# A change to a kernel

A Trainium2 kernel in Tile. Each change is traced through the code before it is run; then its result is given, and at the end why.

## The inputs

From the reference program:

~~~python
kernel_name = 'mk_prb_d1_jaxref_r4_5d60d1'
~~~

The reference program's inputs, by name, type and shape:

~~~text
L0_attn_x: float32 [2, 4096, 512]
L0_attn_W_to_kv: float32 [128, 512]
L0_attn_W_compress: float32 [64, 128]
L0_attn_ln_gamma: float32 [64]
L0_attn_ln_beta: float32 [64]
L0_attn_W_q_comp: float32 [64, 64]
L0_attn_W_kv_comp: float32 [128, 64]
L0_attn_W_comp2lat: float32 [128, 64]
L0_attn_W_out_res: float32 [512, 128]
L0_attn_b_out_res: float32 [512]
L0_ffn_router_w: float32 [16, 512]
L0_ffn_gate_w: float32 [16, 512, 256]
L0_ffn_up_w: float32 [16, 512, 256]
L0_ffn_down_w: float32 [16, 256, 512]
L0_ffn_shared_gate_w: float32 [512, 512]
L0_ffn_shared_up_w: float32 [512, 512]
L0_ffn_shared_down_w: float32 [512, 512]
~~~

## The kernel

This version passes the check below. Parts that the changes do not touch are left out, as marked.

~~~python
from contextlib import ExitStack
import concourse.bass as bass
import concourse.tile as tile
from concourse import mybir
from concourse.masks import make_identity
from concourse._compat import with_exitstack
F32 = mybir.dt.float32
I32 = mybir.dt.int32
U32 = mybir.dt.uint32
AF = mybir.ActivationFunctionType
ALU = mybir.AluOpType
AX = mybir.AxisListType
# ... lines 13 to 15 left out
ORDERED = {mybir.EngineType.PE, mybir.EngineType.DVE, mybir.EngineType.Activation}
P = 128
NB, T, D = 2, 4096, 512
NTOK = NB * T
NT = NTOK // P
NG = NTOK // 512
GPB = T // 512
NPR = T // 256
NPA = 7
DC = 64
NE, FE, FS = 16, 256, 512
TOPK = 2
EPS = 1e-5
NEG = -1e30
SCALE = 1.0 / 8.0
SB = 256
NPF = -(-(NTOK * TOPK - NE * (SB - 1)) // SB)
NBLK = (NTOK * TOPK + NE * (P - 1)) // P
NSG = NBLK - 2 * NPF
NU = NPF + NSG
NSLOT = NBLK * P
WBUFS = 3
GBUFS = 6
@with_exitstack
def tile_mla_then_moe(
    ctx: ExitStack,
    tc: tile.TileContext,
    x: bass.AP,
    W_to_kv: bass.AP,
    W_compress: bass.AP,
    ln_gamma: bass.AP,
    ln_beta: bass.AP,
    W_q_comp: bass.AP,
    W_kv_comp: bass.AP,
    W_comp2lat: bass.AP,
    W_out_res: bass.AP,
    b_out_res: bass.AP,
    router_w: bass.AP,
    gate_w: bass.AP,
    up_w: bass.AP,
    down_w: bass.AP,
    shared_gate_w: bass.AP,
    shared_up_w: bass.AP,
    shared_down_w: bass.AP,
    rope: bass.AP,
    out: bass.AP,
):
    nc = tc.nc
# ... lines 64 to 70 stand in the diff
    def psA(name):
        return ps.tile([P, 2, 512], F32, tag="A", name=name)
    def psB(name):
        return ps.tile([P, 512], F32, tag="B", name=name)
    def psO(name, second=False):
        return ps.tile([P, 512], F32, tag="T" if second else "O", name=name, bufs=1)
    keep = ctx.enter_context(tc.tile_pool(name="keep", bufs=1))
    def kept(shape, dtype, name):
        return keep.tile(shape, dtype, tag=name, name=name)
    ident = kept([P, P], F32, "ident")
    make_identity(nc, ident)
    eps_t = kept([P, 1], F32, "eps_t")
    G.memset(eps_t, EPS)
    mask = kept([P, 512], F32, "mask")
    G.memset(mask, 0.0)
    G.affine_select(out=mask[:, 384:512], in_=mask[:, 384:512], compare_op=ALU.is_ge, fill=NEG,
                    base=0, pattern=[[-1, P]], channel_multiplier=1)
    qT = [kept([P, 512], F32, f"qT{h}") for h in range(GPB)]
    kT = [kept([P, 512], F32, f"kT{h}") for h in range(GPB)]
# ... lines 90 to 106 stand in the diff
    G.memset(tri, 1.0)
    G.affine_select(out=tri, in_=tri, compare_op=ALU.is_gt, fill=0.0, base=0,
                    pattern=[[1, P]], channel_multiplier=-1)
# ... lines 110 to 116 stand in the diff
        gam = pw.tile([P, 1], F32, name="gam")
        bet = pw.tile([P, 1], F32, name="bet")
        RC = pw.tile([P, 4, NE + DC], F32, name="RC")
        Wqk = pw.tile([P, P], F32, name="Wqk")
        Wqk_r = pw.tile([P, P], F32, name="Wqk_r")
        WvT = pw.tile([P, DC], F32, name="WvT")
        b_bc = pw.tile([P, D], F32, name="b_bc")
        Wg = pw.tile([P, 4, FS], F32, name="Wg")
        Wu = pw.tile([P, 4, FS], F32, name="Wu")
        Wd = pw.tile([P, 4, D], F32, name="Wd")
        with tc.tile_pool(name="pro", bufs=1) as pro:
            rw = pro.tile([NE, D], F32, name="rw")
            S.dma_start(out=rw, in_=router_w)
            wtk = pro.tile([P, D], F32, name="wtk")
            S.dma_start(out=wtk, in_=W_to_kv)
            wcm = pro.tile([DC, P], F32, name="wcm")
            S.dma_start(out=wcm, in_=W_compress)
            wqk = pro.tile([P, 2, DC], F32, name="wqk")
            wv = pro.tile([DC, 2, DC], F32, name="wv")
            wcl = pro.tile([P, 2, DC], F32, name="wcl")
            for u in range(2):
                S.dma_start(out=wqk[0:DC, u, :], in_=W_q_comp)
                S.dma_start(out=wqk[DC:P, u, :], in_=W_kv_comp[0:DC, :])
                S.dma_start(out=wv[:, u, :], in_=W_kv_comp[DC:P, :])
                S.dma_start(out=wcl[:, u, :], in_=W_comp2lat)
                S.dma_start(out=gam[u * DC:(u + 1) * DC, :], in_=ln_gamma.unsqueeze(1))
                S.dma_start(out=bet[u * DC:(u + 1) * DC, :], in_=ln_beta.unsqueeze(1))
# ... lines 144 to 166 left out
            V.tensor_copy(WvT, pt[:, P:P + DC])
            for h in (0, DC):
                V.tensor_scalar(Wqk_r[:, h:h + 32], Wqk[:, h + 32:h + 64], -1.0, None, ALU.mult)
                V.tensor_copy(Wqk_r[:, h + 32:h + 64], Wqk[:, h:h + 32])
            pt = psB("pt_wor")
            for c in range(4):
                tr(pt[:, c * P:(c + 1) * P], wor[:, c, :], ident)
            wsum = pro.tile([P, D], F32, name="wsum")
            V.tensor_tensor(wsum, pt, wtk, ALU.add)
            pt = psB("pt_wo")
            mm(out=pt, lhsT=wcl.rearrange("p u d -> p (u d)"), rhs=wsum, start=True, stop=True)
            V.tensor_copy(WO, pt)
        with tc.tile_pool(name="p1", bufs=2) as p1:
            def load_x(g):
                t = p1.tile([P, 4, D], F32, tag="x", name=f"x{g}")
# ... lines 182 to 185 left out
            def rstd_of(mv, n, name):
                r = p1.tile([P, n], F32, tag="rstd", name=name, bufs=4)
                S.activation(r, mv[:, :, 1], AF.Sqrt, bias=eps_t)
                V.reciprocal(r, r)
                return r
            def front(g, xt):
                st = p1.tile([P, 4, 6], F32, tag="st", name=f"st{g}")
                mv = p1.tile([P, 4, 2], F32, tag="mv", name=f"mv{g}")
                for i in range(4):
# ... lines 195 to 207 stand in the diff
                nonlocal run
                j = slice(g * 4, g * 4 + 4)
                idf = p1.tile([P, 4, TOPK], F32, tag="idf", name=f"idf{g}")
                V.tensor_copy(idf, idx8[:, :, 0:TOPK])
                for k in range(TOPK):
                    V.tensor_tensor(oh[k][:, j, :], iot[:, 0:NE].unsqueeze(1).to_broadcast([P, 4, NE]),
                                    idf[:, :, k:k + 1].to_broadcast([P, 4, NE]), ALU.is_equal)
                both = p1.tile([P, 4, NE], F32, tag="both", name=f"both{g}")
                G.tensor_tensor(both, oh[0][:, j, :], oh[1][:, j, :], ALU.add)
                pt = psB(f"prk{g}")
                for u, W in enumerate((tri, ones)):
                    mm(out=pt[:, u * 64:(u + 1) * 64], lhsT=W, rhs=both.rearrange("p i e -> p (i e)"),
                       start=True, stop=True)
                sl = p1.tile([P, 4, NE], F32, tag="sl", name=f"sl{g}")
                for i in range(4):
                    V.tensor_tensor(sl[:, i, :], pt[:, i * NE:(i + 1) * NE], run, ALU.add)
                    nxt = tb.tile([P, NE], F32, tag="run", name=f"run{g}_{i}", bufs=3)
                    V.tensor_tensor(nxt, pt[:, 64 + i * NE:64 + (i + 1) * NE], run, ALU.add)
                    run = nxt
                for k in range(TOPK):
                    t = p1.tile([P, 4, NE], F32, tag="rkt", name=f"rkt{g}_{k}")
                    G.tensor_tensor(t, oh[k][:, j, :], sl, ALU.mult)
                    V.tensor_reduce(rank[k][:, j], t, AX.X, ALU.add)
            def group(g, xt, xn, cn, ahead):
                xnT = p1.tile([P, 4, 512], F32, tag="xnT", name=f"xnT{g}", bufs=1)
                for c in range(4):
                    pt = psB(f"pt{g}_{c}")
                    for i in range(4):
                        tr(pt[:, i * P:(i + 1) * P], xn[:, i, c * P:(c + 1) * P], ident)
                    (S.copy if c % 2 else V.tensor_copy)(xnT[:, c, :], pt)
                plc = psO(f"plc{g}")
                lc = plc.rearrange("p (i f) -> p i f", f=P)
                for i in range(4):
# ... lines 241 to 247 stand in the diff
                mv = p1.tile([P, 4, 2], F32, tag="mv", name=f"mvc{g}")
                for i in range(4):
                    V.bn_stats(st[:, i, :], lc[:, i, NE:NE + DC])
                    V.bn_aggr(mv[:, i, :], st[:, i, :])
                r = rstd_of(mv, 4, f"rc{g}")
                b = g // GPB
                for i in range(4):
                    V.tensor_scalar(cn[:, i, b, :], lc[:, i, NE:NE + DC], mv[:, i, 0:1], r[:, i:i + 1],
                                    ALU.subtract, ALU.mult)
                top8 = p1.tile([P, 4, 8], F32, tag="top8", name=f"top8{g}")
                idx8 = p1.tile([P, 4, 8], U32, tag="idx8", name=f"idx8{g}")
# ... lines 259 to 266 stand in the diff
                    for u, W in enumerate((Wg, Wu)):
                        for c in range(4):
                            mm(out=gu[:, u, :], lhsT=W[:, c, f * P:(f + 1) * P], rhs=xnT[:, c, :],
                               start=(c == 0), stop=(c == 3))
                    sg = p1.tile([P, 512], F32, tag="sg", name=f"sg{g}_{f}")
                    S.activation(sg, gu[:, 0, :], AF.Silu)
                    V.tensor_tensor(hT[:, f, :], sg, gu[:, 1, :], ALU.mult)
                rank_of(g, idx8)
                ac = p1.tile([P, 4, D], F32, tag="ac", name=f"ac{g}", bufs=1)
                for i in range(4):
                    pd = psO(f"pd{g}_{i}", second=(i % 2 == 0))
                    for f in range(4):
                        mm(out=pd, lhsT=hT[:, f, i * P:(i + 1) * P], rhs=Wd[:, f, :],
                           start=(f == 0), stop=(f == 3))
                    V.tensor_tensor(ac[:, i, :], pd, xt[:, i, :], ALU.add)
                nc.sync.dma_start(
                    out=acc_d[g * 512:(g + 1) * 512, :].rearrange("(i p) d -> p i d", p=P), in_=ac
                )
                return nxt
            def project(h, cn):
                cs = p1.tile([P, 2, 512], F32, tag="cs", name=f"cs{h}")
                nc.sync.dma_start(out=cs, in_=rope[:, :, h * 512:(h + 1) * 512])
                pt = psB(f"ptc{h}")
                for i in range(4):
                    tr(pt[:, i * P:(i + 1) * P], cn[:, i].rearrange("p b d -> p (b d)"), ident)
                chT = p1.tile([P, 512], F32, tag="chT", name=f"chT{h}")
                V.tensor_scalar(chT, pt, gam, bet, ALU.mult, ALU.add)
                for w, dst in ((0, qT[h]), (DC, kT[h])):
                    qk = psA(f"qk{h}_{w}")
                    for u, W in enumerate((Wqk, Wqk_r)):
                        for b in range(NB):
                            e = slice(b * DC, (b + 1) * DC)
                            mm(out=qk[e, u, :], lhsT=W[e, w:w + DC], rhs=chT[e, :], start=True, stop=True)
                    ro = p1.tile([P, 2, 512], F32, tag="ro", name=f"ro{h}_{w}")
                    V.tensor_tensor(ro, qk, cs, ALU.mult)
                    G.tensor_tensor(dst, ro[:, 0, :], ro[:, 1, :], ALU.add)
                pv = psA(f"pv{h}")
                for i in range(4):
                    for b in range(NB):
                        e = slice(b * DC, (b + 1) * DC)
                        mm(out=pv[:, b, i * DC:(i + 1) * DC], lhsT=chT[e, i * P:(i + 1) * P],
                           rhs=WvT[e, :], start=True, stop=True)
                S.copy(vv[h].rearrange("p b i d -> p b (i d)"), pv[:, :, 0:4 * DC])
            seq = [b * GPB + h for h in range(GPB) for b in range(NB)]
# ... lines 311 to 313 left out
            for n, g in enumerate(seq):
# ... lines 315 to 318 left out
                    return (t, *front(seq[n + 1], t))
                if g < GPB:
                    cn = p1.tile([P, 4, NB, DC], F32, tag="cn", name=f"cn{g}")
                cur = group(g, *cur, cn, ahead)
                if g >= GPB:
                    project(g - GPB, cn)
    waiting = []
    def exps(n, upto=None):
# ... lines 327 to 333 stand in the diff
            qb = 2 * p + i
            n = (qb + 1) * P
            nch = (n + 511) // 512
            mx = at.tile([P, NB, 8], F32, tag="mx", name=f"mx{qb}", bufs=4)
            sm = at.tile([P, NB, 4], F32, tag="sm", name=f"sm{qb}", bufs=4)
            nb = at.tile([P, NB], F32, tag="nb", name=f"nb{qb}", bufs=4)
# ... lines 340 to 360 stand in the diff
                def piece(c, b, last):
                    w = min(1024, n - c * 1024)
                    E = rows[i][c][:, b, 0:w]
                    S.activation(E, E, AF.Exp, bias=nb[:, b:b + 1], accum_out=sm[:, b, c:c + 1])
                    if last:
                        r = rl[:, :, qb]
                        V.tensor_reduce(r, sm[:, :, 0:len(rows[i])], AX.X, ALU.add)
                        V.reciprocal(r, r)
                for c in range(len(rows[i])):
                    for b in range(NB):
                        last = c == len(rows[i]) - 1 and b == NB - 1
                        waiting.append(((p, c), lambda c=c, b=b, last=last: piece(c, b, last)))
# ... lines 373 to 379 stand in the diff
                for b in range(NB):
                    mm(out=oT[b * DC:(b + 1) * DC, q0:256], lhsT=vv[j // 4][:, b, j % 4, :],
                       rhs=eT[:, b, q0:], start=(j == 0), stop=(j == n - 1))
# ... lines 383 to 389 stand in the diff
            early = max(1, M - 2)
            for m in range(M):
                exps(0, (p, (2 * m + 1) // 8))
                eTs = []
                for u in range(2):
                    j = 2 * m + u
                    i0 = 1 if j == n - 1 else 0
                    pt = psB(f"et{p}_{j}")
                    for b in range(NB):
# ... lines 399 to 404 stand in the diff
                    eTs.append((j, (eT, i0 * P)))
                for f in more[len(more) * m // M:len(more) * (m + 1) // M]:
                    f()
                if m < early:
                    for f in steps[len(steps) * m // early:len(steps) * (m + 1) // early]:
                        f()
                exps(2)
                if late:
                    late.pop()()
# ... lines 414 to 499 stand in the diff
    def add_table(n):
        ol, oht = tabled[n]
        for i in range(4):
            mm(out=ptab[:, 0:NBLK], lhsT=ol[:, i, :], rhs=oht[:, i, :], start=(n == 0 and i == 0),
               stop=(n == fills - 1 and i == 3))
    def experts_of_units():
        fb = tb.tile([P, 1], F32, name="fb")
# ... lines 507 to 514 stand in the diff
        over = tb.tile([P, 1], F32, name="over")
        V.tensor_tensor(over, fb, ft2, ALU.is_ge)
        V.scalar_tensor_tensor(eu, over, -float(NE), eu, ALU.mult, ALU.add)
        V.tensor_scalar(eu, eu, float(NE - 1), None, ALU.min)
        pt = psB("pt_eu")
        tr(pt[0:1, 0:P], eu, ident)
        V.tensor_copy(eb, pt[0:1, 0:NU])
    units = []
    for n in range(NPF):
        units.append((n, [2 * n, 2 * n + 1]))
        if n < NSG:
            units.append((NPF + n, [2 * NPF + n]))
    flow = [(u, blk) for u, blks in units for blk in blks]
    steps2 = [flow[n:n + 2] for n in range(0, len(flow), 2)]
    weights = {}
    gathered = {}
    def fetch(u):
        e = nc.values_load(
            eb[0:1, u:u + 1], engines=[SP], min_val=0, max_val=NE - 1,
            skip_runtime_bounds_check_because="a count of at most 16 flags, held to 15 on the chip",
        )
        k = len(weights) % (WBUFS + 1)
        pool, bufs = (wx, WBUFS) if k < WBUFS else (ex, 1)
        wgu = pool.tile([P, 4, 2 * FE], F32, tag="wgu", name=f"wgu{u}", bufs=bufs)
        wdn = pool.tile([P, 2, D], F32, tag="wdn", name=f"wdn{u}", bufs=bufs)
        nc.sync.dma_start(
            out=wgu[:, :, 0:FE],
            in_=gate_w[bass.ds(e, 1), :, :].rearrange("e (c p) f -> p (e c) f", p=P))
        nc.sync.dma_start(
            out=wgu[:, :, FE:],
            in_=up_w[bass.ds(e, 1), :, :].rearrange("e (c p) f -> p (e c) f", p=P))
        nc.sync.dma_start(
            out=wdn,
            in_=down_w[bass.ds(e, 1), :, :].rearrange("e (c p) f -> p (e c) f", p=P))
        weights[u] = wgu, wdn
    def fetch_for(t, upto=NU):
        todo = steps2[t] if upto == NU else units[:upto]
        for u, _ in todo:
            if u not in weights:
# ... lines 554 to 589 stand in the diff
                x_n = gathered.pop(n)
                pt = psB(f"pxt{n}")
# ... lines 592 to 597 stand in the diff
            pg = psA(f"pg{t}")
            h = ex.tile([P, 2, FE], F32, tag="h", name=f"eh{t}")
            for v, (u, n) in enumerate(steps2[t]):
                for c in range(4):
                    mm(out=pg[:, v, :], lhsT=xt[:, v, c, :], rhs=weights[u][0][:, c, :],
                       start=(c == 0), stop=(c == 3))
            for v, (_, n) in enumerate(steps2[t]):
                sg = ex.tile([P, FE], F32, tag="sg", name=f"esg{n}")
                S.activation(sg, pg[:, v, 0:FE], AF.Silu)
                V.tensor_tensor(h[:, v, :], sg, pg[:, v, FE:], ALU.mult)
            acts[t] = h
        def h_T(t):
            h = acts[t]
            w = len(steps2[t])
# ... lines 612 to 616 left out
            hT = ex.tile([P, 4, P], F32, tag="ehT", name=f"ehT{t}")
            V.tensor_copy(hT[:, 0:2 * w].rearrange("p c t -> p (c t)"), pt[:, 0:w * FE])
            acts[t] = hT
        def down(t):
            hT = acts.pop(t)
            py = psA(f"py{t}")
            for v, (u, n) in enumerate(steps2[t]):
                for c in range(2):
                    mm(out=py[:, v, :], lhsT=hT[:, v * 2 + c, :], rhs=weights[u][1][:, c, :],
# ... lines 626 to 633 stand in the diff
            if t < len(steps2):
                fetch_for(min(t + 2, len(steps2) - 1))
# ... lines 636 to 724 stand in the diff
    'L0_attn_b_out_res', 'L0_ffn_router_w', 'L0_ffn_gate_w', 'L0_ffn_up_w', 'L0_ffn_down_w',
    'L0_ffn_shared_gate_w', 'L0_ffn_shared_up_w', 'L0_ffn_shared_down_w',
]
def _rope():
    import numpy as np
    inv = (np.float32(1.0) / np.float32(10000.0) ** (np.arange(0, DC, 2, dtype=np.float32) / np.float32(DC))).astype(np.float32)
    f = np.arange(T, dtype=np.float32)[None, :] * inv[:, None]
    c, s = np.cos(f), np.sin(f)
    return np.ascontiguousarray(np.stack([np.tile(c, (4, 1)), np.tile(s, (4, 1))], axis=1).astype(np.float32))
def kernel(**inputs):
    import numpy as np
    import concourse.bacc as bacc
    from concourse.bass_utils import run_bass_kernel_spmd as run
    nc = bacc.Bacc("TRN2", target_bir_lowering=False, num_devices=1)
    given = {name: np.ascontiguousarray(inputs[name]) for name in _INS}
    shape = given['L0_attn_x'].shape
    given['L0_attn_x'] = given['L0_attn_x'].reshape(NTOK, D)
    given['rope'] = _rope()
    arrays, args = {}, []
    for name, a in given.items():
        arrays[f"in_{name}_dram"] = a
        args.append(nc.dram_tensor(f"in_{name}_dram", a.shape, mybir.dt.from_np(a.dtype), kind="ExternalInput").ap())
    args.append(nc.dram_tensor("out_0_dram", (NTOK, D), F32, kind="ExternalOutput").ap())
    with tile.TileContext(nc) as tc:
        tile_mla_then_moe(tc, *args)
    r = run(nc, [arrays], core_ids=[0])
    return r.results[0]["out_0_dram"].reshape(shape)
~~~

## The check

Each version is built for the chip and then run in the instruction-level simulator with its race detector on. The run must end, and the outputs must be finite and agree with the reference within bounds. A version can fail by a data race, a semaphore race, a deadlock, NaN or inf, wrong values, a read of memory that it has not written, or a refusal by the build. The simulator fills memory that was never written with NaN and refuses most reads of bytes that still belong to an earlier tile. Tile gives a tile its slot at its first write; tiles of one tag take their slots in the order in which the code first writes them, while other ready work may be reordered; a deadlock over slots is found when the kernel is built.

## Change 1, to the kernel above

~~~diff
--- before.py
+++ after.py
@@ -64,7 +64,7 @@
     mm, tr = nc.tensor.matmul, nc.tensor.transpose
     V, S, G = nc.vector, nc.scalar, nc.gpsimd
     dram = ctx.enter_context(tc.tile_pool(name="dram", bufs=1, space=DRAM))
-    xn_d = dram.tile([NTOK, D], F32, name="xn_d")
+    xn_d = dram.tile([NTOK, D + TOPK], F32, name="xn_d")
     acc_d = dram.tile([NTOK, D], F32, name="acc_d")
     y_d = dram.tile([NSLOT, D], F32, name="y_d")
     ps = ctx.enter_context(tc.tile_pool(name="ps", bufs=2, space=PSUM))
@@ -90,17 +90,15 @@
     vv = [kept([P, NB, 4, DC], F32, f"vv{h}") for h in range(GPB)]
     WO = kept([P, D], F32, "WO")
     rl = kept([P, NB, 2 * NPR], F32, "rl")
-    w1 = kept([P, NT], F32, "w1")
-    w2 = kept([P, NT], F32, "w2")
     pos_all = kept([P, TOPK, NT], U32, "pos_all")
     pos = [pos_all[:, k] for k in range(TOPK)]
     table = kept([P, NBLK], U32, "table")
+    choice = kept([P, NBLK], F32, "choice")
     eb = kept([1, NU], I32, "eb")
     iot = kept([P, NBLK], F32, "iot")
     G.iota(iot, pattern=[[1, NBLK]], base=0, channel_multiplier=0, allow_small_or_imprecise_dtypes=True)
     at = ctx.enter_context(tc.tile_pool(name="at", bufs=2))
-    rt = tc.tile_pool(name="rt", bufs=1)
-    tb = rt.__enter__()
+    tb = ctx.enter_context(tc.tile_pool(name="rt", bufs=1))
     ones = tb.tile([P, P], F32, name="ones")
     G.memset(ones, 1.0)
     tri = tb.tile([P, P], F32, name="tri")
@@ -110,7 +108,6 @@
     oh = [tb.tile([P, NT, NE], F32, name=f"oh{k}") for k in range(TOPK)]
     ranks = tb.tile([P, TOPK, NT], F32, name="ranks")
     rank = [ranks[:, k] for k in range(TOPK)]
-    top2 = tb.tile([P, NT, TOPK], F32, name="top2")
     run = tb.tile([P, NE], F32, name="run0")
     G.memset(run, 0.0)
     with tc.tile_pool(name="p1w", bufs=1) as pw:
@@ -195,13 +192,10 @@
                     V.bn_stats(st[:, i, :], xt[:, i, :])
                     V.bn_aggr(mv[:, i, :], st[:, i, :])
                 r = rstd_of(mv, 4, f"rx{g}")
-                xn = p1.tile([P, 4, D], F32, tag="xn", name=f"xn{g}")
-                for i in range(4):
-                    V.tensor_scalar(xn[:, i, :], xt[:, i, :], mv[:, i, 0:1], r[:, i:i + 1],
+                xn = p1.tile([P, 4, D + TOPK], F32, tag="xn", name=f"xn{g}")
+                for i in range(4):
+                    V.tensor_scalar(xn[:, i, 0:D], xt[:, i, :], mv[:, i, 0:1], r[:, i:i + 1],
                                     ALU.subtract, ALU.mult)
-                nc.sync.dma_start(
-                    out=xn_d[g * 512:(g + 1) * 512, :].rearrange("(i p) d -> p i d", p=P), in_=xn
-                )
                 G.tensor_tensor(xt, xt, b_bc.unsqueeze(1).to_broadcast([P, 4, D]), ALU.add)
                 return (xn,)
             def rank_of(g, idx8):
@@ -241,7 +235,6 @@
                     for c in range(4):
                         mm(out=lc[:, i, 0:NE + DC], lhsT=xnT[:, c, i * P:(i + 1) * P], rhs=RC[:, c, :],
                            start=(c == 0), stop=(c == 3))
-                j0 = g * 4
                 lg = p1.tile([P, 4, NE], F32, tag="lg", name=f"lg{g}")
                 V.tensor_copy(lg, lc[:, :, 0:NE])
                 st = p1.tile([P, 4, 6], F32, tag="st", name=f"stc{g}")
@@ -259,8 +252,18 @@
                 for i in range(4):
                     V.max(out=top8[:, i, :], in_=lg[:, i, :])
                     V.max_index(out=idx8[:, i, :], in_max=top8[:, i, :], in_values=lg[:, i, :])
-                G.tensor_copy(top2[:, j0:j0 + 4, :], top8[:, :, 0:TOPK])
+                dl = p1.tile([P, 4, 1], F32, tag="dl", name=f"dl{g}")
+                V.tensor_tensor(dl, top8[:, :, 1:2], top8[:, :, 0:1], ALU.subtract)
+                S.activation(dl, dl, AF.Exp)
+                ww = p1.tile([P, 4, 1], F32, tag="ww", name=f"ww{g}")
+                V.tensor_scalar(ww, dl, 1.0, None, ALU.add)
+                V.reciprocal(ww, ww)
+                V.tensor_copy(xn[:, :, D:D + 1], ww)
+                V.tensor_tensor(xn[:, :, D + 1:D + 2], dl, ww, ALU.mult)
                 nxt = ahead()
+                nc.sync.dma_start(
+                    out=xn_d[g * 512:(g + 1) * 512, :].rearrange("(i p) d -> p i d", p=P), in_=xn
+                )
                 hT = p1.tile([P, 4, 512], F32, tag="hT", name=f"hT{g}", bufs=1)
                 for f in range(4):
                     gu = psA(f"gu{g}_{f}")
@@ -327,7 +330,10 @@
         while waiting and (n > 0 or (upto is not None and any(k <= upto for k, _ in waiting))):
             waiting.pop(0)[1]()
             n -= 1
-    def score_steps(ring, p):
+    def bank_pair(name):
+        t = psA(name)
+        return t[:, 0, :], t[:, 1, :]
+    def score_steps(E_tile, p, banks=bank_pair):
         rows = ([], [])
         steps = []
         for i in range(2):
@@ -340,21 +346,21 @@
             def chunk(c, i=i, qb=qb, n=n, nch=nch, mx=mx, sm=sm, nb=nb):
                 w = min(512, n - c * 512)
                 if c % 2 == 0:
-                    rows[i].append(ring.tile([P, NB, 1024], F32, tag="E", name=f"E{qb}_{c}"))
+                    rows[i].append(E_tile(p, f"E{qb}_{c}"))
                 E = rows[i][c // 2]
-                sc = psA(f"s{qb}_{c}")
+                sc = banks(f"s{qb}_{c}")
                 q = qT[p // 2][:, (qb % 4) * P:(qb % 4 + 1) * P]
                 for b in range(NB):
                     e = slice(b * DC, (b + 1) * DC)
-                    mm(out=sc[:, b, 0:w], lhsT=q[e, :], rhs=kT[c][e, 0:w], start=True, stop=True)
+                    mm(out=sc[b][:, 0:w], lhsT=q[e, :], rhs=kT[c][e, 0:w], start=True, stop=True)
                 o = (c % 2) * 512
                 for b in range(NB):
                     dst, m = E[:, b, o:o + w], mx[:, b, c:c + 1]
                     if c == nch - 1:
-                        V.tensor_tensor_reduce(out=dst, in0=sc[:, b, 0:w], in1=mask[:, 512 - w:], scale=SCALE,
+                        V.tensor_tensor_reduce(out=dst, in0=sc[b][:, 0:w], in1=mask[:, 512 - w:], scale=SCALE,
                                                scalar=NEG, op0=ALU.add, op1=ALU.max, accum_out=m)
                     else:
-                        V.tensor_scalar(dst, sc[:, b, 0:w], SCALE, None, ALU.mult, ALU.max, accum_out=m)
+                        V.tensor_scalar(dst, sc[b][:, 0:w], SCALE, None, ALU.mult, ALU.max, accum_out=m)
                 if c < nch - 1:
                     return
                 V.tensor_reduce(nb, mx[:, :, 0:nch], AX.X, ALU.max, negate=True)
@@ -373,7 +379,7 @@
             for c in range(nch):
                 steps.append(lambda c=c, chunk=chunk: chunk(c))
         return rows, steps
-    def attention(ring, first, last, rows, extras, alternate):
+    def attention(E_tile, first, last, rows, extras, alternate, E_read=lambda t: None):
         late = []
         def products(p, oT, eTs, n):
             for j, (eT, q0) in eTs:
@@ -383,7 +389,7 @@
             if eTs[-1][0] == n - 1:
                 V.tensor_copy(qT[p // 2][:, (p % 2) * 256:(p % 2 + 1) * 256], oT[:, 0:256])
         for p in range(first, last):
-            nxt, steps = score_steps(ring, p + 1) if p + 1 < last else (None, [])
+            nxt, steps = score_steps(E_tile, p + 1) if p + 1 < last else (None, [])
             oT = psO(f"oT{p}", alternate and p % 2 == 1)
             more = extras(p)
             n, M = 2 * p + 2, p + 1
@@ -399,6 +405,9 @@
                         for i in range(i0, 2):
                             tr(pt[:, b * 256 + i * P:b * 256 + (i + 1) * P],
                                rows[i][j // 8][:, b, (j % 8) * P:(j % 8 + 1) * P], ident)
+                    if j % 8 == 7 or j == n - 1:
+                        for i in range(2):
+                            E_read(rows[i][j // 8])
                     eT = at.tile([P, NB, 256], F32, tag="eT", name=f"eT{p}_{j}", bufs=5)
                     (V.tensor_copy if u == 1 and alternate and m % 3 == 0 else S.copy)(
                         eT[:, :, i0 * P:], pt.rearrange("p (b q) -> p b q", b=NB)[:, :, i0 * P:])
@@ -414,86 +423,96 @@
                 late.append(lambda p=p, oT=oT, eTs=eTs, n=n: products(p, oT, eTs, n))
             rows = nxt
         late.pop()()
+    ring_k = ctx.enter_context(tc.tile_pool(name="rk", bufs=4))
     on_way = tc.tile_pool(name="wx", bufs=1)
     wx = on_way.__enter__()
-    ring_a = tc.tile_pool(name="ra", bufs=8)
+    ring_a = tc.tile_pool(name="ra", bufs=4)
     ra_ = ring_a.__enter__()
+    def E_of(pool, name):
+        return pool.tile([P, NB, 1024], F32, tag="E", name=name)
+    def E_first(p, name):
+        return E_of(ring_k if p % 2 else ra_, name)
+    assert NPA % 2 == 1
     in_order = tc.manual_schedule(engines=ORDERED)
     in_order.__enter__()
-    rows, todo = score_steps(ra_, 0)
+    rows, todo = score_steps(E_first, 0)
     for f in todo:
         f()
     exps(9)
-    tok = tb.tile([P, NT], F32, name="tok")
+    tok = tb.tile([P, TOPK, NT], F32, name="tok")
     pid = tb.tile([P, 1], F32, name="pid")
     G.iota(pid, pattern=[[1, 1]], base=0, channel_multiplier=1, allow_small_or_imprecise_dtypes=True)
-    G.iota(tok, pattern=[[P, NT]], base=0, channel_multiplier=1, allow_small_or_imprecise_dtypes=True)
-    cnt_i = tb.tile([P, NE], I32, name="cnt_i")
-    V.tensor_copy(cnt_i, run)
-    V.tensor_scalar(cnt_i, cnt_i, SB.bit_length() - 1, None, ALU.logical_shift_right)
-    fr = tb.tile([P, 2, NE], F32, name="fr")
-    V.tensor_copy(fr[:, 0, :], cnt_i)
-    rem = tb.tile([P, NE], F32, name="rem")
-    V.scalar_tensor_tensor(rem, fr[:, 0, :], -float(SB), run, ALU.mult, ALU.add)
-    V.tensor_scalar(cnt_i, rem, float(P - 1), None, ALU.add)
-    V.tensor_scalar(cnt_i, cnt_i, P.bit_length() - 1, None, ALU.logical_shift_right)
-    V.tensor_copy(fr[:, 1, :], cnt_i)
-    ca = tb.tile([P, 2, NE], F32, name="ca")
-    cb = tb.tile([P, 2, NE], F32, name="cb")
-    V.tensor_copy(ca, fr)
-    s = 1
-    while s < NE:
-        V.tensor_copy(cb[:, :, 0:s], ca[:, :, 0:s])
-        V.tensor_tensor(cb[:, :, s:], ca[:, :, s:], ca[:, :, 0:NE - s], ALU.add)
-        ca, cb = cb, ca
-        s *= 2
+    G.iota(tok, pattern=[[1, TOPK], [TOPK * P, NT]], base=0, channel_multiplier=TOPK, allow_small_or_imprecise_dtypes=True)
     ft2 = tb.tile([P, 1], F32, name="ft2")
-    V.tensor_scalar(ft2, ca[:, 0, NE - 1:NE], 2.0, None, ALU.mult)
-    exc = tb.tile([P, 2, NE], F32, name="exc")
-    V.tensor_tensor(exc, ca, fr, ALU.subtract)
     code = tb.tile([P, NE], F32, name="code")
-    V.scalar_tensor_tensor(code, fr[:, 0, :], 128.0, exc[:, 0, :], ALU.mult, ALU.add)
-    off = tb.tile([P, NE], F32, name="off")
-    V.scalar_tensor_tensor(off, fr[:, 0, :], -2.0, exc[:, 1, :], ALU.mult, ALU.add)
-    V.tensor_scalar(off, off, ft2, None, ALU.add)
-    V.scalar_tensor_tensor(code, code, 256.0, off, ALU.mult, ALU.add)
+    sums = [tb.tile([P, 2, NE], F32, name=f"sums{u}") for u in range(2)]
     codes = tb.tile([P, TOPK, NT], F32, name="codes")
-    for k in range(TOPK):
-        (V if k == 0 else G).tensor_tensor(oh[k], oh[k], code.unsqueeze(1).to_broadcast([P, NT, NE]), ALU.mult)
-    for k in range(TOPK):
-        V.tensor_reduce(codes[:, k, :], oh[k], AX.X, ALU.add)
-    ci = tb.tile([P, TOPK, NT], U32, name="ci")
-    V.tensor_copy(ci, codes)
-    part = tb.tile([P, TOPK, NT], U32, name="part")
-    field = []
-    for shift, bits in ((15, 7), (8, 7), (0, 8)):
-        V.tensor_scalar(part, ci, shift, (1 << bits) - 1, ALU.logical_shift_right, ALU.bitwise_and)
-        f_k = tb.tile([P, TOPK, NT], F32, name=f"field{shift}")
-        V.tensor_copy(f_k, part)
-        field.append(f_k)
-    fF, fA, fB = field
-    V.scalar_tensor_tensor(fF, fF, float(SB), ranks, ALU.mult, ALU.is_le)
-    V.scalar_tensor_tensor(fB, fA, -2.0, fB, ALU.mult, ALU.add)
-    V.tensor_tensor(fB, fB, fF, ALU.mult)
-    V.scalar_tensor_tensor(fA, fA, float(SB), ranks, ALU.mult, ALU.add)
-    V.scalar_tensor_tensor(fA, fB, float(P), fA, ALU.mult, ALU.add)
-    V.tensor_copy(pos_all, fA)
     lo = tb.tile([P, TOPK, NT], F32, name="lo")
     hi = tb.tile([P, TOPK, NT], F32, name="hi")
-    V.tensor_scalar(part, pos_all, P - 1, None, ALU.bitwise_and)
-    V.tensor_copy(lo, part)
-    V.tensor_scalar(part, pos_all, 7, None, ALU.logical_shift_right)
-    V.tensor_copy(hi, part)
+    def offsets():
+        cnt_i = tb.tile([P, NE], I32, name="cnt_i")
+        V.tensor_copy(cnt_i, run)
+        V.tensor_scalar(cnt_i, cnt_i, SB.bit_length() - 1, None, ALU.logical_shift_right)
+        fr = tb.tile([P, 2, NE], F32, name="fr")
+        V.tensor_copy(fr[:, 0, :], cnt_i)
+        rem = tb.tile([P, NE], F32, name="rem")
+        V.scalar_tensor_tensor(rem, fr[:, 0, :], -float(SB), run, ALU.mult, ALU.add)
+        V.tensor_scalar(cnt_i, rem, float(P - 1), None, ALU.add)
+        V.tensor_scalar(cnt_i, cnt_i, P.bit_length() - 1, None, ALU.logical_shift_right)
+        V.tensor_copy(fr[:, 1, :], cnt_i)
+        ca, cb = sums
+        V.tensor_copy(ca, fr)
+        s = 1
+        while s < NE:
+            V.tensor_copy(cb[:, :, 0:s], ca[:, :, 0:s])
+            V.tensor_tensor(cb[:, :, s:], ca[:, :, s:], ca[:, :, 0:NE - s], ALU.add)
+            ca, cb = cb, ca
+            s *= 2
+        V.tensor_scalar(ft2, ca[:, 0, NE - 1:NE], 2.0, None, ALU.mult)
+        exc = tb.tile([P, 2, NE], F32, name="exc")
+        V.tensor_tensor(exc, ca, fr, ALU.subtract)
+        V.scalar_tensor_tensor(code, fr[:, 0, :], 128.0, exc[:, 0, :], ALU.mult, ALU.add)
+        off = tb.tile([P, NE], F32, name="off")
+        V.scalar_tensor_tensor(off, fr[:, 0, :], -2.0, exc[:, 1, :], ALU.mult, ALU.add)
+        V.tensor_scalar(off, off, ft2, None, ALU.add)
+        V.scalar_tensor_tensor(code, code, 256.0, off, ALU.mult, ALU.add)
+        sums[:] = [ca, cb]
+    def offsets_of_tokens():
+        for k in range(TOPK):
+            (V if k == 0 else G).tensor_tensor(oh[k], oh[k], code.unsqueeze(1).to_broadcast([P, NT, NE]), ALU.mult)
+        for k in range(TOPK):
+            V.tensor_reduce(codes[:, k, :], oh[k], AX.X, ALU.add)
+    def slots():
+        ci = tb.tile([P, TOPK, NT], U32, name="ci")
+        V.tensor_copy(ci, codes)
+        part = tb.tile([P, TOPK, NT], U32, name="part")
+        field = []
+        for shift, bits in ((15, 7), (8, 7), (0, 8)):
+            V.tensor_scalar(part, ci, shift, (1 << bits) - 1, ALU.logical_shift_right, ALU.bitwise_and)
+            f_k = tb.tile([P, TOPK, NT], F32, name=f"field{shift}")
+            V.tensor_copy(f_k, part)
+            field.append(f_k)
+        fF, fA, fB = field
+        V.scalar_tensor_tensor(fF, fF, float(SB), ranks, ALU.mult, ALU.is_le)
+        V.scalar_tensor_tensor(fB, fA, -2.0, fB, ALU.mult, ALU.add)
+        V.tensor_tensor(fB, fB, fF, ALU.mult)
+        V.scalar_tensor_tensor(fA, fA, float(SB), ranks, ALU.mult, ALU.add)
+        V.scalar_tensor_tensor(fA, fB, float(P), fA, ALU.mult, ALU.add)
+        V.tensor_copy(pos_all, fA)
+        V.tensor_scalar(part, pos_all, P - 1, None, ALU.bitwise_and)
+        V.tensor_copy(lo, part)
+        V.tensor_scalar(part, pos_all, 7, None, ALU.logical_shift_right)
+        V.tensor_copy(hi, part)
     ptab = psO("ptab", second=True)
     def fill_table(n):
         j, k = n // TOPK * 4, n % TOPK
-        ol = ra_.tile([P, 4, P], F32, tag="ol", name=f"ol{n}", bufs=2)
+        ol = ra_.tile([P, 4, P], F32, tag="ol", name=f"ol{n}", bufs=3)
         V.tensor_tensor(ol, iot[:, 0:P].unsqueeze(1).to_broadcast([P, 4, P]),
                         lo[:, k, j:j + 4].unsqueeze(2).to_broadcast([P, 4, P]), ALU.is_equal)
         oht = ra_.tile([P, 4, NBLK], F32, tag="oht", name=f"oht{n}", bufs=3)
         V.tensor_tensor(oht, iot.unsqueeze(1).to_broadcast([P, 4, NBLK]),
                         hi[:, k, j:j + 4].unsqueeze(2).to_broadcast([P, 4, NBLK]), ALU.is_equal)
-        G.tensor_tensor(oht, oht, tok[:, j:j + 4].unsqueeze(2).to_broadcast([P, 4, NBLK]), ALU.mult)
+        G.tensor_tensor(oht, oht, tok[:, k, j:j + 4].unsqueeze(2).to_broadcast([P, 4, NBLK]), ALU.mult)
         tabled.append((ol, oht))
     tabled = []
     fills = NT // 4 * TOPK
@@ -507,8 +526,8 @@
         V.tensor_scalar(fb, pid, float(NPF), None, ALU.add)
         V.scalar_tensor_tensor(fb, pid, 2.0, fb, ALU.mult, ALU.min)
         ends = tb.tile([P, 2 * NE], F32, name="ends")
-        V.tensor_scalar(ends[:, 0:NE], ca[:, 0, :], 2.0, None, ALU.mult)
-        V.tensor_scalar(ends[:, NE:], ca[:, 1, :], ft2, None, ALU.add)
+        V.tensor_scalar(ends[:, 0:NE], sums[0][:, 0, :], 2.0, None, ALU.mult)
+        V.tensor_scalar(ends[:, NE:], sums[0][:, 1, :], ft2, None, ALU.add)
         V.tensor_scalar(ends, ends, fb, None, ALU.is_le)
         eu = tb.tile([P, 1], F32, name="eu")
         V.tensor_reduce(eu, ends, AX.X, ALU.add)
@@ -554,36 +573,36 @@
                 fetch(u)
     def gather_for(t):
         for _, n in steps2[t] if t < len(steps2) else []:
-            x_n = wx.tile([P, D], F32, tag="xg", name=f"xg{n}", bufs=GBUFS)
+            x_n = wx.tile([P, D + TOPK], F32, tag="xg", name=f"xg{n}", bufs=GBUFS)
             G.indirect_dma_start(
                 out=x_n, out_offset=None, in_=xn_d,
                 in_offset=bass.IndirectOffsetOnAxis(ap=table[:, n:n + 1], axis=0))
             gathered[n] = x_n
-    def choice_weights():
-        V.tensor_tensor(w1, top2[:, :, 1], top2[:, :, 0], ALU.subtract)
-        S.activation(w2, w1, AF.Exp)
-        V.tensor_scalar(w1, w2, 1.0, None, ALU.add)
-        V.reciprocal(w1, w1)
-        V.tensor_tensor(w2, w2, w1, ALU.mult)
-    filling = [lambda: fill_table(0)]
+    def table_done():
+        both = tb.tile([P, NBLK], U32, name="both")
+        V.tensor_copy(both, ptab[:, 0:NBLK])
+        V.tensor_scalar(table, both, 1, None, ALU.logical_shift_right)
+        V.tensor_scalar(both, both, 1, None, ALU.bitwise_and)
+        V.tensor_copy(choice, both)
+    filling = [offsets, experts_of_units, lambda: fetch_for(0, WBUFS), offsets_of_tokens, slots]
+    filling += [lambda: fill_table(0), lambda: fill_table(1)]
     for n in range(fills):
-        if n + 1 < fills:
-            filling.append(lambda n=n: fill_table(n + 1))
+        if n + 2 < fills:
+            filling.append(lambda n=n: fill_table(n + 2))
         filling.append(lambda n=n: add_table(n))
-    filling.append(lambda: V.tensor_copy(table, ptab[:, 0:NBLK]))
-    filling[6:6] = [experts_of_units, lambda: fetch_for(0, WBUFS)]
-    filling += [lambda: [gather_for(t) for t in range(GBUFS // 2)], choice_weights]
+    filling += [table_done, lambda: [gather_for(t) for t in range(GBUFS // 2)]]
     macros = NPA * (NPA + 1) // 2 - NPA
     def fill(p):
         k = len(filling)
         done = p * (p + 1) // 2
         return filling[k * done // macros:k * (done + p + 1) // macros]
-    attention(ra_, 0, NPA, rows, fill, False)
+    attention(E_first, 0, NPA, rows, fill, False)
     ring_a.__exit__(None, None, None)
     with tc.tile_pool(name="ex", bufs=2) as ex:
         fetch_for(1)
         xts = {}
         acts = {}
+        slot_w = {}
         def x_T(t):
             xt = ex.tile([P, 2, 4, P], F32, tag="xt", name=f"xt{t}")
             for v, (_, n) in enumerate(steps2[t]):
@@ -592,6 +611,10 @@
                 for c in range(4):
                     tr(pt[:, c * P:(c + 1) * P], x_n[:, c * P:(c + 1) * P], ident)
                 V.tensor_copy(xt[:, v].rearrange("p c t -> p (c t)"), pt)
+                w = ex.tile([P, 1], F32, tag="sw", name=f"sw{n}", bufs=10)
+                V.tensor_tensor(w, x_n[:, D + 1:D + 2], x_n[:, D:D + 1], ALU.subtract)
+                V.scalar_tensor_tensor(w, w, choice[:, n:n + 1], x_n[:, D:D + 1], ALU.mult, ALU.add)
+                slot_w[n] = w
             xts[t] = xt
         def gate_up(t):
             xt = xts.pop(t)
@@ -626,8 +649,11 @@
                        start=(c == 0), stop=(c == 1))
             for v, (_, n) in enumerate(steps2[t]):
                 y = ex.tile([P, D], F32, tag="y", name=f"y{n}", bufs=4)
-                S.copy(y, py[:, v, :])
+                S.activation(y, py[:, v, :], AF.Copy, scale=slot_w.pop(n))
                 S.dma_start(out=y_d[n * P:(n + 1) * P, :], in_=y)
+        rows, todo = score_steps(E_first, NPA, lambda name: [psB(f"{name}_{b}") for b in range(NB)])
+        half = len(todo) // 2
+        t0 = len(steps2) - 2 - len(todo)
         for t in range(2):
             x_T(t)
         for t in range(len(steps2) + 1):
@@ -636,89 +662,75 @@
                 if t:
                     gather_for(t - 1 + GBUFS // 2)
                 gate_up(t)
+            if t0 <= t < t0 + len(todo):
+                todo[t - t0]()
             if t:
                 down(t - 1)
+            if t == t0 + half or t == t0 + len(todo):
+                exps(99)
             if t + 2 < len(steps2):
                 x_T(t + 2)
             if t < len(steps2):
                 h_T(t)
-    in_order.__exit__(None, None, None)
     on_way.__exit__(None, None, None)
-    rt.__exit__(None, None, None)
+    rb_ = ctx.enter_context(tc.tile_pool(name="rb", bufs=8))
     fin = ctx.enter_context(tc.tile_pool(name="fin", bufs=2))
-    rb_ = ctx.enter_context(tc.tile_pool(name="rb", bufs=12))
-    def rows_of(t, p):
-        return [t[b * T + p * 256:b * T + (p + 1) * 256, :].rearrange("(i p) d -> p i d", p=P)
-                for b in range(NB)]
+    live = []
+    def E_rest(p, name):
+        pool = rb_ if sum(t[0] is rb_ for t in live) < 8 else ring_k
+        t = E_of(pool, name)
+        live.append((pool, t))
+        return t
+    def E_read(t):
+        live[:] = [e for e in live if e[1] is not t]
+    parts = {}
     def load_parts(p):
-        ac = fin.tile([P, NB, 2, D], F32, tag="ac", name=f"fac{p}")
-        for b, r in enumerate(rows_of(acc_d, p)):
-            nc.sync.dma_start(out=ac[:, b], in_=r)
-        ys = {}
+        if p >= NPR:
+            return
+        tiles = {}
         for i in range(2):
             for b in range(NB):
-                for k in range(TOPK):
-                    t = fin.tile([P, D], F32, tag=f"fy{k}", name=f"fy{p}_{i}_{b}_{k}", bufs=6)
-                    j = b * (NT // NB) + 2 * p + i
-                    G.indirect_dma_start(
-                        out=t, out_offset=None, in_=y_d,
-                        in_offset=bass.IndirectOffsetOnAxis(ap=pos[k][:, j:j + 1], axis=0))
-                    ys[i, b, k] = t
-        return ac, ys
-    def combine_steps(p, parts):
-        ac, ys = parts
-        def project(i):
-            qb = 2 * p + i
-            po = psA(f"po{qb}")
-            for b in range(NB):
-                e = slice(b * DC, (b + 1) * DC)
-                mm(out=po[:, b, :], lhsT=qT[p // 2][e, (qb % 4) * P:(qb % 4 + 1) * P], rhs=WO[e, :],
-                   start=True, stop=True)
-            for b in range(NB):
-                a = ac[:, b, i, :]
-                V.scalar_tensor_tensor(a, po[:, b, :], rl[:, b, qb:qb + 1], a, ALU.mult, ALU.add)
-        def add(i, b):
-            j = b * (NT // NB) + 2 * p + i
-            a = ac[:, b, i, :]
-            V.scalar_tensor_tensor(a, ys[i, b, 0], w1[:, j:j + 1], a, ALU.mult, ALU.add)
-            V.scalar_tensor_tensor(a, ys[i, b, 1], w2[:, j:j + 1], a, ALU.mult, ALU.add)
-            if i == 1:
-                nc.sync.dma_start(out=rows_of(out, p)[b], in_=ac[:, b])
-        return [lambda: project(0), lambda: add(0, 0), lambda: add(0, 1),
-                lambda: project(1), lambda: add(1, 0), lambda: add(1, 1)]
-    rows, todo = score_steps(rb_, NPA)
-    for f in todo:
-        f()
-    exps(99)
+                j = b * (NT // NB) + 2 * p + i
+                t = fin.tile([P, D], F32, tag="ac", name=f"fac{j}", bufs=12)
+                nc.sync.dma_start(out=t, in_=acc_d[j * P:(j + 1) * P, :])
+                tiles[i, b] = j, t
+        for k in range(TOPK):
+            for j, t in tiles.values():
+                G.indirect_dma_start(
+                    out=t, out_offset=None, in_=y_d,
+                    in_offset=bass.IndirectOffsetOnAxis(ap=pos[k][:, j:j + 1], axis=0),
+                    compute_op=ALU.add)
+        parts[p] = tiles
+    def combine(p, i):
+        if i == 0:
+            load_parts(p + 2)
+        qb = 2 * p + i
+        po = psA(f"po{qb}")
+        for b in range(NB):
+            e = slice(b * DC, (b + 1) * DC)
+            mm(out=po[:, b, :], lhsT=qT[p // 2][e, (qb % 4) * P:(qb % 4 + 1) * P], rhs=WO[e, :],
+               start=True, stop=True)
+        for b in range(NB):
+            j, a = parts[p][i, b]
+            V.scalar_tensor_tensor(a, po[:, b, :], rl[:, b, qb:qb + 1], a, ALU.mult, ALU.add)
+            nc.sync.dma_start(out=out[j * P:(j + 1) * P, :], in_=a)
     done = list(range(NPA))
-    parts = {done[0]: load_parts(done[0])}
-    def combine(c, then):
-        fs = combine_steps(c, parts.pop(c))
-        first = fs[0]
-        def start():
-            if then is not None:
-                parts[then] = load_parts(then)
-            first()
-        return [start] + fs[1:]
-    def sums(p):
-        out_ = []
-        for _ in range(2):
+    def sums_of(p):
+        steps = [lambda: None] * 6 if p == NPA else []
+        for _ in range(1 if p == NPA else 2):
             if done:
                 c = done.pop(0)
-                then = c + 1 if c + 1 < NPR else None
-                out_ += [lambda k=k, c=c, then=then: step_of(c, then, k) for k in range(6)]
+                steps += [lambda c=c, i=i: combine(c, i) for i in range(2)]
         done.append(p)
-        return out_
-    started = {}
-    def step_of(c, then, k):
-        if k == 0:
-            started[c] = combine(c, then)
-        started[c][k]()
-    with tc.manual_schedule(engines=ORDERED):
-        attention(rb_, NPA, NPR, rows, sums, True)
-        for c in done:
-            for k in range(6):
-                step_of(c, c + 1 if c + 1 < NPR else None, k)
+        return steps
+    live += [(ring_k, t) for r in rows for t in r]
+    for p in range(2):
+        load_parts(p)
+    attention(E_rest, NPA, NPR, rows, sums_of, True, E_read)
+    for c in done:
+        for i in range(2):
+            combine(c, i)
+    in_order.__exit__(None, None, None)
 _INS = [
     'L0_attn_x', 'L0_attn_W_to_kv', 'L0_attn_W_compress', 'L0_attn_ln_gamma', 'L0_attn_ln_beta',
     'L0_attn_W_q_comp', 'L0_attn_W_kv_comp', 'L0_attn_W_comp2lat', 'L0_attn_W_out_res',
~~~

### Trace

1. Hunks in order.
- `xn_d` rows grow from 512 to 514 floats.
- `w1`, `w2`, `top2` go; `choice` [P,143] is added; pool `rt` lives to the end.
- `front` writes `xn[:, i, 0:D]`; its store moves into `group`, after the two weights are written in columns D and D+1.
- `score_steps` takes `E_tile` and `banks`; `attention` takes `E_read`.
- Ring E is split into `ring_k` (4), `ra_` (4) and later `rb_` (8).
- The routing arithmetic becomes closures in `filling`; `tok` holds 2·token+k; `ol` gets 3 buffers.
- `table_done` splits table and choice; `xg` has 514 columns; tag `sw` has 10 buffers; `y` is scaled in ScalarE.
- Scores of pair 7 move into the expert loop, on tag B.
- The final phase accumulates y into `ac` tiles (12) by indirect DMA.

2. Constants. NT=64, GPB=8, NPR=16. NPF=ceil(12304/256)=49, NBLK=18416//128=143, NSG=45, NU=94. `flow` has 143 blocks, so `steps2` has 72 entries, the last with one block.

3. Does every element of `xn` exist before its store? Columns 0..511 come from `front`; `V.tensor_copy(xn[:, :, D:D+1], ww)` and the `tensor_tensor` into D+1 fill the rest, before the `dma_start`. With two slots, `ahead()` in group g writes xn of g+1 into the slot of g-1, whose store was issued in group g-1. No cycle. The weights are 1/(1+e) and e/(1+e) with e=exp(l2-l1), equal to the removed `choice_weights`.

4. Table encoding. The iota gives k + 256·n + 2·p, which is 2·(128n+p)+k, at most 16383 and exact in fp32. `table_done` shifts right by 1 for the token and masks with 1 for the choice, on U32. Empty slots give token 0, choice 0: in bounds and finite. `x_T` forms (w2-w1)·choice+w1, which selects the right weight.

5. Closure order. `filling` has 5+2+62+2=71 entries and macros=21; p=5 covers done 15..21, so all run before p=6. `offsets` binds `sums[:] = [ca, cb]` with the finished sums (four swaps) before `experts_of_units` reads `sums[0]`; `ft2` and `code` are written there too. `run` is read through the closure after the last group. In the table, fills n, n+1 and n+2 live together, matching three slots each for `ol` and `oht`; fill n+2 reuses the slot of n-1 after `add_table(n-1)`. Closed.

6. E tiles in the first attention. Pairs alternate pools: even in `ra_`, odd in `ring_k`. Pairs 4, 5, 6 and 7 need two tiles per row block, so 4 each. Pair 6 is written during attention 5, after all transposes of pair 4 were issued; pair 7 reuses the slots of pair 5. Fits four slots.

7. Scores in the expert loop. Both row blocks of pair 7 have 4 chunks, so `len(todo)`=8, t0=62, trips 62..69. At t=66 `exps(99)` handles block 14 (finished at t=65), at t=70 block 15. Each chunk takes both B slots; earlier B readers (the copies in `x_T`) precede in the DVE order, and the two head products go to separate banks. Can the PE wait on a later DVE instruction? No: with two slots, each B tile's reader stands before the first write of the next B tile but one.

8. `sw` tiles: at `x_T(t+2)`, `down(t-1)` has been emitted, so steps t..t+2 hold at most 6 of 10. `xg`: `gather_for(t+2)` reuses slots of step t-1, already read by its `x_T`. The ScalarE operand `scale=slot_w.pop(n)` is a [128,1] fp32 SBUF pointer; the Trainium skill's ScalarE page allows per-partition pointer scales.

9. E tiles in the last attention: can 8+4 run out? Pairs 8..11 need 6, pairs 12..15 need 8. Worst candidate is p=12, scoring 13: M=13, early=11, 14 steps with tiles at steps 0,2,4,6,7,9,11,13. Reads free two tiles at m=3, 7, 11, 12. Live after m=0: 9; m=2: 10; m=3: 6+3=9; m=6: 6+5=11; m=7: 4+6=10; m=9: 4+7=11; m=10: 4+8=12. Exactly 12. p=13 peaks at 11, p=14 at 11, p=11 at 10, p=8..10 at 12 or less. When `rb_` counts 8 live, `ring_k` therefore has a free slot. `E_read` runs after the transposes and before that trip's `steps`, so bookkeeping matches code order. Blocks of one pair have equal list lengths, because 2p+1 is odd. Frees are not in allocation order (both rows' first tiles go together); slots come from a free pool, so this closes.

10. Final phase. `load_parts(p+2)` at `combine(p,0)` puts 4 tiles into the slots of p-1, whose output stores were emitted in `combine(p-1,·)`; three pairs × 4 = 12. `sums_of` pops 0, then 1,2, 3,4, ..., ascending, so each pair is loaded before use. Combine 13 in attention 14 starts at m=7, after the late product of 13 at m=0; combine 15 runs after the loop's last `late.pop()()`. `qT` is thus complete.

11. Accumulating gathers. Two go to each `t`, after its plain load. The Trainium skill's DMA page warns that a write landing inside an accumulate is lost, unless the earlier DMA's semaphore is awaited. All three write the same tracked tile, so write-after-write dependencies give those waits, across the SP load, k=0 and k=1. The issuing engine is GpSimd, as accumulation requires. `y_d` rows are already weighted, so load + y0 + y1 + attention equals the former sum. `V.scalar_tensor_tensor` then waits on the last DMA.

12. Space, bytes per partition with 32-byte padding. keep: 512+32+2048+3·16384+2048+256+512+576+576+384+576=56672. `at`: 256+128+128+10240=10752. `rt`: about 16224. `ring_k`: 32768. `wx`: 3·12288+6·2080=49344. `ra_`: 32768+6144+6912=45824. Sum 211584, against about 208 KiB: about 1,200 left. Expert phase: 116416+49344+39232=204992. Last phase: 116416+65536+24576=206528. Projection phase about 202112. It fits, narrowly; the skill says only about 208 KiB.

13. Pool nesting: `ra_` closes before `ex` opens, `ex` and `wx` close before `rb_` and `fin` open; `rt` and `ring_k` sit below in the exit stack. LIFO holds.

14. Weighing. No failing line was found. The riskiest access is the pair of accumulating gathers into one `ac` tile, closed by the tracked write-after-write on `t`. The tightest counts are 12 live E tiles at p=12, m=10, and about 1,200 spare bytes. Forecast: the version passes.

Verdict before the run: it passes the check (chance of passing: 82 in 100).

### Result

The version passed the check. It also gave the right result on a Trainium2 chip.

## Why change 1 passed

A near version deadlocked:

~~~text
DeadlockException: Deadlock detected!
Tile fac30_13062 (needed by I-13063, InstDMACopy from kernel.py::688) is waiting for a slot of tag 'ac' of pool 'fin' (bufs=12); all of that tag's slots are held by fac24_12277, fac25_12281, fac26_12505, fac27_12509, fac28_12738, fac29_12742, fac56_12279, fac57_12283, fac58_12507, fac59_12511, fac60_12740, fac61_12744.
Tile E29_4_12714 (needed by I-12718, InstTensorScalarPtr from kernel.py::363) is waiting for a slot of tag 'E' of pool 'rk' (bufs=4); all of that tag's slots are held by E26_4_12112, E26_6_12159, E29_0_12630, E29_2_12681.
[cut]
~~~

From that version to this one:

~~~diff
--- before.py
+++ after.py
@@ -380,5 +380,5 @@
                 steps.append(lambda c=c, chunk=chunk: chunk(c))
         return rows, steps
-    def attention(E_tile, first, last, rows, extras, alternate):
+    def attention(E_tile, first, last, rows, extras, alternate, E_read=lambda t: None):
         late = []
         def products(p, oT, eTs, n):
@@ -406,4 +406,7 @@
                             tr(pt[:, b * 256 + i * P:b * 256 + (i + 1) * P],
                                rows[i][j // 8][:, b, (j % 8) * P:(j % 8 + 1) * P], ident)
+                    if j % 8 == 7 or j == n - 1:
+                        for i in range(2):
+                            E_read(rows[i][j // 8])
                     eT = at.tile([P, NB, 256], F32, tag="eT", name=f"eT{p}_{j}", bufs=5)
                     (V.tensor_copy if u == 1 and alternate and m % 3 == 0 else S.copy)(
@@ -673,8 +676,12 @@
     rb_ = ctx.enter_context(tc.tile_pool(name="rb", bufs=8))
     fin = ctx.enter_context(tc.tile_pool(name="fin", bufs=2))
-    given = []
+    live = []
     def E_rest(p, name):
-        given.append(name)
-        return E_of(rb_ if (len(given) - 1) % 12 < 8 else ring_k, name)
+        pool = rb_ if sum(t[0] is rb_ for t in live) < 8 else ring_k
+        t = E_of(pool, name)
+        live.append((pool, t))
+        return t
+    def E_read(t):
+        live[:] = [e for e in live if e[1] is not t]
     parts = {}
     def load_parts(p):
@@ -717,7 +724,8 @@
         done.append(p)
         return steps
+    live += [(ring_k, t) for r in rows for t in r]
     for p in range(2):
         load_parts(p)
-    attention(E_rest, NPA, NPR, rows, sums_of, True)
+    attention(E_rest, NPA, NPR, rows, sums_of, True, E_read)
     for c in done:
         for i in range(2):
~~~

The easiest place to break was slot supply for tag 'E' in the last attention. Rows are written one row at a time, but the first tiles of both rows are released together, so releases do not follow the order of writing. `pool = rb_ if sum(t[0] is rb_ for t in live) < 8 else ring_k` keeps it right: it picks by tiles still live. At most 12 are live (pair 12, m=10), so at most 11 precede any new one; with 8 in `rb_`, at most 3 sit in `ring_k`.

The near version chose by `(len(given) - 1) % 12 < 8`. By that count E26_0 to E26_6 (32 to 35) and E29_0 to E29_6 (44 to 47) go to pool 'rk', E27 and E28 to `rb_`. E29_4 falls at m=9 of pair 13, when the last transposes that read E26_4 (m=11) and E26_6 (m=13) are still to come. Those two, E29_0 and E29_2 hold the four slots, exactly as the message lists, while `rb_` holds six of eight. The ordered engines cannot reach the m=11 transposes, so nothing frees. The fac30 wait is likely a consequence: fac24's combine lies behind the same stall.

The rule, from message and code: the slot chosen must not be one whose freeing read lies behind the waiting write on the ordered engines.

The trace in hindsight. Step 9 decided it: the recount gives 12 live tiles at p=12, m=10, and 11 at p=13 and p=14. It also noted that "Frees are not in allocation order", the very fact that the near version's fixed count ignored.

The build settles the space doubt of step 12 (211584 of about 212,800 bytes). The simulator and the chip's right result support step 11 on the accumulating gathers, whose waits rest on Tile's tracking rather than a printed semaphore. The projection-phase total, "about 202112", rests partly on left-out lines.

To carry over. When a ring is split over two pools and tiles are released in another order than they are written, count live tiles per pool at each write, by the loop's own trips, not only the total.
